# A change to a kernel

A Trainium2 kernel in raw Bass. Each change is traced through the code before it is run; then its result is given, and at the end why.

## The inputs

From the reference program:

~~~python
kernel_name = 'mk_conv_attn_hybrid_d2_conv_nchw256_r2_5ba38e'
~~~

The reference program's inputs, by name, type and shape:

~~~text
x: float32 [2, 128, 32, 32]
L0_conv_wq: float32 [128, 128]
L0_conv_bq: float32 [128]
L0_conv_wk: float32 [128, 128]
L0_conv_bk: float32 [128]
L0_conv_wv: float32 [128, 128]
L0_conv_bv: float32 [128]
L0_conv_gamma: float32 [128]
L0_conv_beta: float32 [128]
L1_attn_Wqkv: float32 [128, 3072]
L1_attn_bqkv: float32 [3072]
L1_attn_W0: float32 [1024, 128]
L1_attn_b0: float32 [128]
L1_ffn_Wr: float32 [128, 8]
L1_ffn_br: float32 [8]
L1_ffn_W1: float32 [8, 128, 256]
L1_ffn_b1: float32 [8, 256]
L1_ffn_W2: float32 [8, 256, 128]
L1_ffn_b2: float32 [8, 128]
L1_ffn_gamma: float32 [128]
L1_ffn_beta: float32 [128]
~~~

## The kernel

This version passes the check below. Parts that the changes do not touch are left out, as marked.

~~~python
from contextlib import ExitStack
import concourse.bass as bass
from concourse import mybir
F32 = mybir.dt.float32
BF16 = mybir.dt.bfloat16
F32R = mybir.dt.float32r
U32 = mybir.dt.uint32
ALU = mybir.AluOpType
ACT = mybir.ActivationFunctionType
AX_X = mybir.AxisListType.X
P = 128
NEG = -1.0e30
BIG = 3.0e38
BAND_KEYS = 362
def build(nc, t):
    x_in, out = t["x"], t["out"]
    B, C, H, W = x_in.shape
    HW = H * W
    N = B * HW
    assert C == P and W == 32 and B == 2
    GN_SIZE = C // 32
    BAND = BAND_KEYS
    KEYS = 3 * P
    BLOCKS = HW // P
    RUN = 16
    LINES = HW // RUN
    SHEARED = HW + RUN * RUN
    BUFS = 4
    D = C
    HEADS = t["L1_attn_Wqkv"].shape[1] // (3 * D)
    GROUP_AT = [0]
    for r in range(3):
        GROUP_AT.append(GROUP_AT[-1] + (HW - r + 2) // 3)
    SCORE_SCALE = float(D) ** -0.5
    TILES = HW // P
    PER_IMAGE = TILES
    E = t["L1_ffn_Wr"].shape[1]
# ... lines 38 to 54 left out
    with ctx:
        def sb(name, shape, dt=F32):
            return ctx.enter_context(nc.sbuf_tensor(name, shape, dt))
        def sem(name):
            return ctx.enter_context(nc.semaphore(name))
        ps = ctx.enter_context(nc.psum_tensor("ps", [P, 8 * 512], F32))
        def bank(n, lo=0, hi=512, rows=P):
            return ps[0:rows, n * 512 + lo:n * 512 + hi]
        def slot(n, lo=0, hi=1024):
            return ps[:, n * 1024 + lo:n * 1024 + hi]
        ident = sb("ident", [P, P])
        ident_b = sb("ident_b", [P, P], BF16)
# ... lines 67 to 70 left out
        head_sel = sb("head_sel", [9 * HEADS, HEADS, P], BF16)
# ... lines 72 to 76 left out
        NROWS = NVEC + E * FC + E
        NCOLS = NROWS + 3 * HEADS
        cols = sb("cols", [P, NCOLS])
        VEC = {n: cols[:, i:i + 1] for i, n in enumerate(
            ["L0_conv_bq", "L0_conv_bk", "L0_conv_bv", "L0_conv_gamma", "L0_conv_beta",
             "L1_attn_b0", "L1_ffn_gamma", "L1_ffn_beta"])}
        b1_all = cols[:, NVEC:NVEC + E * FC].rearrange("p (e f) -> p e f", f=FC)
        b2_all = cols[:, NVEC + E * FC:NROWS]
        bqkv = cols[:, NROWS:NCOLS].rearrange("p (j h) -> p j h", j=3)
        wqkv = sb("wqkv", [P, HEADS, 3, D])
        bqkv_q = sb("bqkv_q", [P, 3, HEADS])
        w0 = sb("w0", [P, HEADS, D])
# ... lines 89 to 93 left out
        centred = xq
        with ExitStack() as conv_only:
            conv_k_hi, conv_k_lo = (
                conv_only.enter_context(nc.sbuf_tensor(n, [P, 2, HW], F32R)) for n in ("conv_k_hi", "conv_k_lo"))
        squares = sb("squares", [P, N])
        xn = sb("xn", [P, N])
        queries_full = xq[:, 0:HW]
        vtok = sb("vtok", [P, 2, BLOCKS, C])
        conv_e = sb("conv_e", [P, 2, SHEARED])
        conv_o = conv_e[:, :, :].rearrange("p b n -> p (b n)")[:, 0:N]
        x1 = sb("x1", [P, N])
        ROWS = N // P
        mean_window = sb("mean_window", [P, 2 * ROWS - 1])
        row_sel = sb("row_sel", [ROWS, ROWS, P])
        rstd = sb("rstd", [ROWS, 2, P])
        norm_eps = sb("norm_eps", [P, 1])
        st = sb("st", [P, 64])
        bn6 = sb("bn6", [P, 6, 6])
# ... lines 112 to 117 left out
        with ExitStack() as middle:
            kT_hi, kT_lo, qT_hi, qT_lo = (
                middle.enter_context(nc.sbuf_tensor(n, [P, 2, HW], F32R)) for n in ("kT_hi", "kT_lo", "qT_hi", "qT_lo"))
        with ExitStack() as values_phase:
            t1, _, xs = (values_phase.enter_context(nc.sbuf_tensor(n, shape, F32)) for n, shape in (
# ... lines 123 to 132 left out
        with ExitStack() as key_input:
            xk = key_input.enter_context(nc.sbuf_tensor("xk", [P, 2, HW], F32))
# ... lines 135 to 140 stand in the diff
        diag_junk = sb("diag_junk", [P, P])
        diag_all = sb("diag_all", [P, HEADS * 2 * TILES])
# ... lines 143 to 148 left out
        vb = sb("vb", [P, 3, HEADS])
        vb_rest = sb("vb_rest", [P, 3, HEADS])
        vb3 = sb("vb3", [P, 3, 3, 3, HEADS], BF16)
# ... lines 152 to 164 stand in the diff
        b2sum = sb("b2sum", [P, 2])
        rt = sb("rt", [P, 12, 2, E])
# ... lines 167 to 170 left out
        hid = conv_o[:, :].rearrange("p (n f c) -> p n f c", n=2, f=FC)
        tokens_out = xv[:, :, :].rearrange("p b n -> p (b n)")
# ... lines 173 to 180 stand in the diff
        gn_stats, gn_apart, gn_square, gn_var, gn_root, gn_rstd = (sem(n) for n in (
            "gn_stats", "gn_apart", "gn_square", "gn_var", "gn_root", "gn_rstd"))
        ws_ready = [sem(f"ws_ready{b}") for b in range(2)]
        cb_ps, cb_sb = (sem(n) for n in ("cb_ps", "cb_sb"))
        k_ps, k_sb, k_lo_sb, q_ps, q_sb, q_lo_sb, v_ps, v_sb = (sem(n) for n in (
            "k_ps", "k_sb", "k_lo_sb", "q_ps", "q_sb", "q_lo_sb", "v_ps", "v_sb"))
# ... lines 187 to 195 stand in the diff
            return {n: sem(f"ln{k}_{n}") for n in (
                "mean", "centred", "square", "var", "sqrt", "rstd", "spread", "out")}
        LN = [ln_sems(k) for k in range(3)]
        k_hi, k_split, q_hi, q_full, q_split = (sem(n) for n in ("k_hi", "k_split", "q_hi", "q_full", "q_split"))
        job_ps, exp_done, tile_maxed = (sem(n) for n in ("job_ps", "exp_done", "tile_maxed"))
        bq_ready = sem("bq_ready")
        a_exp, a_sum, a3_ready, aT_ps, aT_sb = (sem(n) for n in ("a_exp", "a_sum", "a3_ready", "aT_ps", "aT_sb"))
        xv_ready = sem("xv_ready")
        ab_ps, xs_sb, xs_used = (sem(n) for n in ("ab_ps", "xs_sb", "xs_used"))
        t1_ready, t1_beta = sem("t1_ready"), sem("t1_beta")
        mb_ready, lg_ps, r_in, r_exp = (sem(n) for n in ("mb_ready", "logits_ps", "r_in", "r_exp"))
        idx_ready, w1_ready, w2_ready = sem("idx_ready"), sem("w1_ready"), sem("w2_ready")
        h_ps, h_full, h_sb, h_lo, y_ps, u_ready = (sem(n) for n in (
# ... lines 209 to 215 stand in the diff
        CHUNKS = HW // 512
        def score_bank(n):
# ... lines 218 to 220 left out
        def conv_at(step, lag):
            return step - lag if 0 <= step - lag < CONV_TILES else None
# ... lines 223 to 232 left out
        def sheared(b, i):
            start = conv_e[:, b, i * P:i * P + P]
            return bass.AP(tensor=start.tensor, offset=start.offset,
                           ap=[list(start.ap[0]), [RUN, P // RUN], [RUN + 1, RUN]])
        THIRDS = ((0, 22, 0), (22, 43, 2), (43, 64, 1))
        UNITS = 2 * HEADS
        SLOTS = 4
        def unit(u):
            return u // HEADS, u % HEADS
        def unit_jobs(u):
            jobs = []
# ... lines 244 to 254 stand in the diff
            return JOB_AT[job] % SLOTS
        SUMS_SLOT = (1, 0)
        block = ctx.enter_context(nc.Block())
        @block.sync
        def _(sp):
            for b in range(2):
                sp.dma_start(xq[:, b * HW:(b + 1) * HW], t["x_queries"][:, b, :]).then_inc(xq_in[b], 16)
# ... lines 262 to 267 stand in the diff
            sp.dma_start(w1[:, :, :], t["L1_ffn_W1"].rearrange("e c f -> c e f")).then_inc(ffn_in, 16)
            sp.dma_start(w2[:, :, :, :],
                         t["L1_ffn_W2"].rearrange("e (g f) c -> f e g c", f=P)).then_inc(ffn_in, 16)
            sp.dma_start(wr[:, :], t["L1_ffn_Wr"]).then_inc(ffn_in, 16)
            sp.dma_start(br[:, :], t["L1_ffn_br"].rearrange("(a e) -> a e", a=1)).then_inc(ffn_in, 16)
            of = out.rearrange("b c h w -> c b (h w)")
            for n in range(4):
                sp.wait_ge(out_ready, n + 1)
                b, half = n // 2, n % 2
                sp.dma_start(of[:, b, half * 512:(half + 1) * 512],
                             conv_o[:, n * 512:(n + 1) * 512]).then_inc(out_sem, 16)
            sp.wait_ge(out_sem, 64)
        @block.gpsimd
        def _(pool):
            g = nc.gpsimd
            count = [0]
            def step(inst):
                inst.then_inc(pool_step, 1)
                count[0] += 1
                pool.wait_ge(pool_step, count[0])
# ... lines 288 to 308 left out
            for part in range(3):
                inst = g.affine_select(out=head_sel[:, :, :], in_=head_sel[:, :, :], compare_op=ALU.not_equal,
# ... lines 311 to 314 left out
                else:
                    inst.then_inc(consts, 1)
            g.memset(probs[:, :, BAND:KEYS], 0.0).then_inc(zeroed, 1)
            g.memset(conv_e[:, :, :], 0.0).then_inc(zeroed, 1)
            pool.wait_ge(conv_w_in, 16)
            pool.wait_ge(gn_rstd, 4)
            g.tensor_scalar(conv_ws[:, 1, 1:3, :], conv_wT[:, 1:3, :], st[:, 23:24], 1.0, ALU.mult, ALU.mult)\
                .then_inc(ws_ready[1], 1)
            g.tensor_scalar(conv_ws[:, 1, 0, :], conv_wT[:, 0, :], st[:, 23:24], -1.0, ALU.mult, ALU.mult)\
# ... lines 324 to 329 stand in the diff
                    g.tensor_copy(vb3[:, :, part, copy, :], src[:, :, :]).then_inc(vb3_ready, 1)
                pool.wait_ge(vb3_ready, 3 * part + 3)
                if rest is not None:
                    step(g.tensor_tensor(rest[:, :, :], src[:, :, :], vb3[:, :, part, 0, :], ALU.subtract))
            def queries_remainder(u):
                pool.wait_ge(q_full, 3 * u + 3)
                g.tensor_tensor(qT_lo[:, u % 2, :], queries_full, qT_hi[:, u % 2, :].bitcast(F32), ALU.subtract)\
                    .then_inc(q_split, 1)
# ... lines 338 to 344 stand in the diff
                            g.tensor_copy(xv[:, image, lo:hi], xn[:, tok:tok + hi - lo]).then_inc(xv_ready, 1)
            for c in range(4):
                pool.wait_ge(xn_hi_ready, c + 1)
                at = slice(c * 512, (c + 1) * 512)
                g.tensor_tensor(xn_lo[:, at], xn[:, at], xn_hi[:, at].bitcast(F32), ALU.subtract)\
# ... lines 350 to 362 left out
        def _(act):
# ... lines 364 to 368 left out
            def load_table(function):
                n = probes[0]
                probes[0] += 1
                a.activation(table_probe[:, n:n + 1], ones[:, 0:1], function)
# ... lines 373 to 406 left out
            for s in range(CONV_STEPS):
                n = conv_at(s, LAG_T)
                if n is not None:
                    act.wait_ge(ct_ps, n + 1)
                    a.copy(probsT[:, n % BUFS, :], bank(out_bank(n), 0, KEYS)).then_inc(ct_sb, 1)
                n = conv_at(s, 0)
                if n is not None:
                    act.wait_ge(cm_sb, n + 1)
                    a.activation(probs[:, n % BUFS, 0:BAND], probs[:, n % BUFS, 0:BAND], ACT.Exp,
                                 bias=negmax[:, n % BUFS:n % BUFS + 1], scale=-1.0,
                                 accum_out=psums[:, n % BUFS:n % BUFS + 1]).then_inc(ce_sb, 1)
                n = conv_at(s, LAG_V)
                if n is not None:
# ... lines 420 to 424 left out
                    a.activation(sheared(b, i), bank(out_bank(n), KEYS, 512).rearrange("p (j r) -> p j r", r=RUN),
                                 ACT.Identity, bias=conv_b[:, 2, b:b + 1]).then_inc(cx_sb, 1)
                if s in STEP_JOB:
# ... lines 428 to 453 stand in the diff
                             ACT.Square).then_inc(LN[k]["square"], 1)
            def root(k, n, var_bank):
# ... lines 456 to 468 stand in the diff
                act.wait_ge(job_ps, JOB_AT["keys", u, 0] + 1)
                for lo, hi, j, _ in groups(1, b):
                    a.activation(kT_hi[:, u % 2, lo:hi], slot(job_slot(("keys", u, 0)), lo, hi), ACT.Identity,
                                 bias=bqkv[:, j, h:h + 1]).then_inc(k_hi, 1)
            def evacuate_queries(u):
                b, h = unit(u)
# ... lines 475 to 480 stand in the diff
                                     bias=bqkv_q[:, j, h:h + 1], scale=SCORE_SCALE).then_inc(signal, 1)
            def exponential(u, n):
# ... lines 483 to 486 left out
                a.activation(exps[:, n % 2, :], slot(job_slot(("score", u, n))), ACT.Exp,
                             bias=nmax_all[:, col:col + 1], accum_out=sum_all[:, col:col + 1]).then_inc(exp_done, 1)
            def weights_exponential(b):
                act.wait_ge(a_sum, b + 1)
                at = slice(b * HEADS * TILES, (b + 1) * HEADS * TILES)
                a.activation(a_all[:, at], a_rest[:, at], ACT.Exp).then_inc(a_exp, 1)
            def take_turned(b, n):
                if b:
                    act.wait_ge(aT_ps, 1)
                else:
                    act.wait_ge(job_ps, JOB_AT["turned", 0, 0] + 1)
# ... lines 498 to 503 stand in the diff
                        evacuate_keys(u + 1)
                    if n == 1 and u + 1 < UNITS:
                        evacuate_queries(u + 1)
# ... lines 507 to 513 stand in the diff
            load_table(ACT.Sqrt)
            def add_beta(b):
                act.wait_ge(t1_ready, 3 * b + 3)
                at = slice(b * HW, (b + 1) * HW)
                a.activation(x1[:, at], t1[:, at], ACT.Identity, bias=VEC["L1_ffn_beta"]).then_inc(t1_beta, 1)
            def round_tokens(c):
                act.wait_ge(LN[1]["out"], c + 1)
                a.copy(xn_hi[:, c * 512:(c + 1) * 512], xn[:, c * 512:(c + 1) * 512]).then_inc(xn_hi_ready, 1)
            square(1, 0)
            square(1, 1)
            root(1, 0, 2)
            add_beta(0)
            square(1, 2)
            square(1, 3)
            root(1, 1, 4)
            load_table(ACT.Exp)
            round_tokens(0)
            round_tokens(1)
            add_beta(1)
            round_tokens(2)
            round_tokens(3)
            for n, (src, e_at, col) in enumerate((
# ... lines 536 to 567 left out
        def _(pe):
# ... lines 569 to 602 left out
            def taken(kind, c):
                pe.wait_ge({"k": k_lo_sb, "q": q_lo_sb, "v": v_sb}[kind], c + 1)
# ... lines 605 to 627 left out
            for s in range(CONV_STEPS):
# ... lines 629 to 649 left out
                if n is not None:
# ... lines 651 to 662 left out
                    last.then_inc(ct_ps, 1)
                n = conv_at(s, LAG_V)
                if n is not None:
# ... lines 666 to 668 left out
                    for k in range(3):
                        last = mm(bank(out_bank(n), KEYS, 512), vtok[:, b, (i + k) % BLOCKS, :],
                                  probsT[:, n % BUFS, k * P:(k + 1) * P], start=(k == 0), stop=(k == 2))
                    last.then_inc(co_ps, 1)
                step_job(s)
                if s == 0:
# ... lines 675 to 700 stand in the diff
            def variances(k, part, n, c):
                chunks = LN_PARTS[k][part]
                pe.wait_ge(LN[k]["square"], c + 1)
                for i in range(4 * c, 4 * c + 4):
                    last = mm(bank(n, 0, P, rows=ROWS), mean_window[:, ROWS - 1 - i:2 * ROWS - 1 - i],
                              squares[:, i * P:(i + 1) * P], start=i == 4 * chunks[0],
                              stop=i == 4 * chunks[-1] + 3)
                if c == chunks[-1]:
                    last.then_inc(LN[k]["var"], 1)
            def spread(k, c, n):
                part = [c in chunks for chunks in LN_PARTS[k]].index(True)
                pe.wait_ge(LN[k]["rstd"], part + 1)
                for i in range(4 * c, 4 * c + 4):
                    last = mm(bank(n, i % 4 * P, (i % 4 + 1) * P), row_sel[:, i, :], rstd[:, part, :],
# ... lines 715 to 742 stand in the diff
                kind, u, n = JOBS[g - SLOTS]
                if kind == "score":
                    pe.wait_ge(exp_done, u * TILES + n + 1)
                elif kind == "keys":
# ... lines 747 to 752 stand in the diff
                b, h = unit(u)
                section = 1 if kind == "keys" else 0
                slot_free(JOB_AT[kind, u, 0])
                for at, n, j, tok in segments(section, b):
                    last = mm(slot(job_slot((kind, u, 0)), at, at + n), wqkv[:, h, j, :], xn[:, tok:tok + n],
                              start=True, stop=True)
                last.then_inc(job_ps, 1)
            def scores(u, tile):
# ... lines 761 to 766 left out
                for half in range(2):
                    at = slice(half * 512, (half + 1) * 512)
# ... lines 769 to 771 left out
                    last = mm(tgt, keys_lo, qT_hi[:, u % 2, at], start=False, stop=True)
                last.then_inc(job_ps, 1)
            def turn(b, n, signal):
                pe.wait_ge(a3_ready, 3 * b + 3)
                tgt = bank(n, rows=9 * HEADS).bitcast(BF16)
                for i in range(TILES):
                    last = nc.tensor.transpose(tgt[:, i * P:(i + 1) * P],
# ... lines 779 to 791 stand in the diff
                else:
                    project(kind, u)
            def value_biases(b):
                opened = set()
                for at, n, j, _ in segments(2, b):
                    first = at // 512 not in opened
                    opened.add(at // 512)
                    mm(slot(SUMS_SLOT[b], at, at + n), vbT[:, j, :], aT[:, b, at:at + n], start=first, stop=False,
                       skip_group_check=True)
            def broadcast(u):
                b, h = unit(u)
                if u >= 2:
                    pe.wait_ge(xs_sb, u - 1)
                for half in range(2):
                    last = mm(slot(2 + u % 2, half * 512, (half + 1) * 512), head_sel[:, h, :],
                              aT[:, b, half * 512:(half + 1) * 512], start=True, stop=True)
                last.then_inc(ab_ps, 1)
            def value_products(u):
                b, h = unit(u)
                pe.wait_ge(xs_sb, u + 1)
                for at, n, j, _ in segments(2, b):
                    last = mm(slot(SUMS_SLOT[b], at, at + n), fold[:, h, j, :], xs[:, u % 2, at:at + n],
                              start=False, stop=False, skip_group_check=True)
                last.then_inc(xs_used, 1)
# ... lines 816 to 822 left out
            for u in range(UNITS):
# ... lines 824 to 830 left out
                if u == 3:
                    pe.wait_ge(exp_done, UNITS * TILES)
                    turn(1, 2 * SUMS_SLOT[1], aT_ps)
                if u == 11:
                    pe.wait_ge(t1_ready, 3)
                    channel_means(1, 0, t1, "mean", 2)
                    channel_means(1, 1, t1, "mean", 3)
                if u == 14:
                    pe.wait_ge(LN[1]["centred"], 2)
                    variances(1, 0, 2, 0)
                    variances(1, 0, 2, 1)
            spread(1, 0, 2)
            spread(1, 1, 3)
            pe.wait_ge(t1_ready, 6)
            channel_means(1, 2, t1, "mean", 0)
            channel_means(1, 3, t1, "mean", 1)
            variances(1, 1, 4, 2)
            variances(1, 1, 4, 3)
            spread(1, 2, 5)
            spread(1, 3, 6)
            pe.wait_ge(ffn_in, 64)
            for c in range(4):
                pe.wait_ge(mb_ready, c + 1)
                b = c // 2
                mm(bank(2, b * E, (b + 1) * E), mbb[:, c, :], wr[:, :], start=c % 2 == 0, stop=False)
                if c % 2:
                    last = mm(bank(2, b * E, (b + 1) * E), ones[0:1, :], br[:, :], start=False, stop=True)
            last.then_inc(lg_ps, 1)
            def hidden(n):
                b, half, k = n // 4, n // 2 % 2, n % 2
# ... lines 861 to 864 left out
                at = slice((n // 2) * 512, (n // 2 + 1) * 512)
                for f in range(FC):
# ... lines 867 to 870 left out
                    mm(tgt, w1_lo[:, b, k, of], xn_hi[:, at], start=False, stop=True).then_inc(h_ps, 1)
# ... lines 872 to 910 left out
        def _(dve):
            v = nc.vector
            count = [0]
            def step(inst):
                inst.then_inc(dve_step, 1)
                count[0] += 1
                dve.wait_ge(dve_step, count[0])
# ... lines 918 to 1019 left out
            channel_stats(1, 768, 896, 15)
            channel_stats(1, 896, HW, 16)
# ... lines 1022 to 1045 stand in the diff
                                ALU.subtract).then_inc(LN[k]["centred"], 1)
            def reciprocals(k, n):
                dve.wait_ge(LN[k]["sqrt"], n + 1)
                v.reciprocal(rstd[:, n, :], rstd[:, n, :]).then_inc(LN[k]["rstd"], 1)
            def normalise(k, c, spread_bank, out_to, sums=None):
                dve.wait_ge(LN[k]["spread"], c + 1)
                at = slice(c * 512, (c + 1) * 512)
                if sums is None:
                    inst = v.tensor_tensor(out_to[:, at], centred[:, at], bank(spread_bank), ALU.mult)
                else:
                    inst = v.tensor_tensor_reduce(out=out_to[:, at], in0=bank(spread_bank), in1=centred[:, at],
# ... lines 1057 to 1069 stand in the diff
                for lo, hi, j, _ in groups(1, b):
                    inst = v.scalar_tensor_tensor(kT_lo[:, u % 2, lo:hi], slot(job_slot(("keys", u, 0)), lo, hi),
                                                  bqkv[:, j, h:h + 1], kT_hi[:, u % 2, lo:hi].bitcast(F32),
                                                  ALU.add, ALU.subtract)
                inst.then_inc(k_split, 1)
            def maximum(u, tile):
                col = u * TILES + tile
                place = job_slot(("score", u, tile))
                dve.wait_ge(job_ps, JOB_AT["score", u, tile] + 1)
# ... lines 1079 to 1103 left out
            def weights_next(b, n, whole, rest):
                dve.wait_ge(a3_ready, 3 * b + n)
                step(v.tensor_tensor(by_tile(rest, b), by_tile(whole, b),
                                     a3[:, b * TILES:(b + 1) * TILES, 0, n - 1, :], ALU.subtract))
                weights_part(b, n, rest)
            keys_remainder(0)
            for u in range(UNITS):
                for n in range(TILES):
# ... lines 1112 to 1117 stand in the diff
                        weights_first(0)
                    if (u, n) == (HEADS, 6):
                        weights_next(0, 1, a_all, a_rest)
                    if (u, n) == (HEADS, 7):
                        weights_next(0, 2, a_rest, a_all)
            dve.wait_ge(xv_ready, 6)
            def scale_tokens(u):
                b, h = unit(u)
                dve.wait_ge(ab_ps, u + 1)
                if u >= 2:
                    dve.wait_ge(xs_used, u - 1)
                v.tensor_tensor(xs[:, u % 2, :], xv[:, b, :], slot(2 + u % 2), ALU.mult).then_inc(xs_sb, 1)
            def add_values(b, r):
                if r == 0:
                    dve.wait_ge(xs_used, (b + 1) * HEADS)
                lo, hi = GROUP_AT[r], GROUP_AT[r + 1]
                v.scalar_tensor_tensor(t1[:, b * HW + r:(b + 1) * HW:3], slot(SUMS_SLOT[b], lo, hi),
                                       VEC["L1_attn_b0"], x1[:, b * HW + r:(b + 1) * HW:3], ALU.add, ALU.add)\
                    .then_inc(t1_ready, 1)
            for u in range(UNITS):
# ... lines 1138 to 1144 left out
                    weights_next(1, 2, a_rest, a_all)
                if 9 <= u <= 11:
                    add_values(0, u - 9)
                if u in (13, 14):
                    dve.wait_ge(t1_ready, 3)
                    centre(1, u - 13, t1, u - 11)
            reciprocals(1, 0)
            for r in range(3):
                add_values(1, r)
            normalise(1, 0, 2, xn, mb[:, 0:1])
            normalise(1, 1, 3, xn, mb[:, 1:2])
            dve.wait_ge(t1_ready, 6)
            centre(1, 2, t1, 0)
            centre(1, 3, t1, 1)
            def chunk_mean(c):
                dve.wait_ge(LN[1]["out"], c + 1)
                v.tensor_scalar(mbb[:, c, :], ones[:, :], mb[:, c:c + 1], 1.0 / HW, ALU.mult, ALU.mult)\
                    .then_inc(mb_ready, 1)
            chunk_mean(0)
            chunk_mean(1)
            reciprocals(1, 1)
            normalise(1, 2, 5, xn, mb[:, 2:3])
            normalise(1, 3, 6, xn, mb[:, 3:4])
            chunk_mean(2)
            chunk_mean(3)
            def softmax_input(src, col):
                v.tensor_reduce(rs_[:, col, :], src, AX_X, ALU.max, negate=True).then_inc(r_in, 1)
            def softmax_output(n, e_at, out_at, col):
                dve.wait_ge(r_exp, n)
                step(v.reciprocal(rs_[:, col + 1, :], rs_[:, col, :]))
                for b in range(2):
                    v.tensor_scalar(rt[:, out_at, b, :], rt[:, e_at, b, :], rs_[:, col + 1, b:b + 1], None,
                                    ALU.mult).then_inc(dve_step, 1)
# ... lines 1178 to 1262 left out
def kernel(**inputs):
# ... lines 1264 to 1274 left out
    _, _, h, w = inputs["x"].shape
    hw = h * w
    place = np.arange(hw)
    of_query = (48 * (place // 16) + 49 * (place % 16)) % hw
    turned = np.empty(hw, dtype=np.int64)
# ... lines 1280 to 1290 left out
    heads = inputs["L1_attn_Wqkv"].shape[1] // (3 * 128)
    vectors = [inputs[n][None] for n in ("L0_conv_bq", "L0_conv_bk", "L0_conv_bv", "L0_conv_gamma", "L0_conv_beta",
                                         "L1_attn_b0", "L1_ffn_gamma", "L1_ffn_beta")]
# ... lines 1294 to 1299 stand in the diff
        "x_keys": inputs["x"].reshape(2, 128, hw)[:, :, of_key].transpose(1, 0, 2),
        "conv_wT": np.stack([inputs[f"L0_conv_{n}"].T for n in ("wq", "wk", "wv")], axis=1),
        "band": np.where(np.stack(pieces, axis=1), 0.0, -NEG).astype(ml_dtypes.bfloat16),
    }
    for name, a in layouts.items():
        arrays[f"laid_{name}"] = np.ascontiguousarray(a)
        tensors[name] = nc.dram_tensor(f"laid_{name}", a.shape, mybir.dt.from_np(a.dtype), kind="ExternalInput").ap()
# ... lines 1307 to 1309 left out
~~~

## The check

Each version is built for the chip and then run in the instruction-level simulator with its race detector on. The run must end, and the outputs must be finite and agree with the reference within bounds. A version can fail by a data race, a semaphore race, a deadlock, NaN or inf, wrong values, a read of memory that it has not written, or a refusal by the build. The simulator fills memory that was never written with NaN and refuses most reads of bytes that still belong to an earlier tile. The race detector takes semaphore waits and drains, with what follows from them, as order. Queue order serves between TensorE's matmuls and transposes, except in the row-tile case below; on another engine it does not order a compute instruction's write after an earlier compute instruction's read, whatever the distance. It also counts as data races, when nothing orders them, two engines on one PSUM bank and 32-partition quadrant, reads included; two matmuls from different row tiles of one tiling mode into one bank and quadrant; and two Pool instructions in which different Q7 cores both read or both write the same 16 partitions, the cores being counted from each operand's start partition. A wait on an engine's compute instruction covers its earlier compute instructions. Most reads of SBUF or PSUM bytes last written under another tensor's name are refused, padding included.

## Change 1, to the kernel above

~~~diff
--- before.py
+++ after.py
@@ -135,6 +135,7 @@
         fold = sb("fold", [P, HEADS, 3, D])
         with ExitStack() as conv_mask:
             band = conv_mask.enter_context(nc.sbuf_tensor("band_sb", [P, PER_IMAGE, BAND], BF16))
+            wvT = conv_mask.enter_context(nc.sbuf_tensor("wvT", [P, HEADS, 3, C], F32))
         xn_hi = sb("xn_hi", [P, N], F32R)
         xn_lo = sb("xn_lo", [P, N], F32R)
         exps = sb("exps", [P, 2, HW], BF16)
@@ -152,13 +153,8 @@
         vbT = sb("vbT", [9 * HEADS, 3, P], BF16)
         xv = sb("xv", [P, 2, HW])
         FOLD_BANKS = 3 * HEADS // 4
-        FOLD_AT = (5, 7, 6, 5, 7, 6)
-        def wvT(n):
-            place = xv[:, :, :].rearrange("p b n -> p (b n)") if n < 4 else \
-                vtok[:, :, :, :].rearrange("p b n c -> p (b n c)")[:, 0:N]
-            return place[:, n % 4 * 512:(n % 4 + 1) * 512]
-        def wvT_block(n):
-            return wvT(n // 4)[:, n % 4 * D:(n % 4 + 1) * D]
+        FOLD_AT = (6, 7, 1, 2, 6, 7)
+        VB_BANK = 0
         fold_flat = fold[:, :, :, :].rearrange("p h j d -> p (h j d)")
         mb = sb("mb", [P, 4])
         mbb = sb("mbb", [P, 4, P])
@@ -173,8 +169,8 @@
         xq_in, xk_in = ([sem(f"{n}_landed{b}") for b in range(2)] for n in ("xq", "xk"))
         x_in_sem = sem("x_landed")
         mask_in = sem("mask_landed")
-        conv_w_in, cols_in, wqkv_in, w0_in, ffn_in = (sem(n) for n in (
-            "conv_w_landed", "cols_landed", "wqkv_landed", "w0_landed", "ffn_landed"))
+        conv_w_in, cols_in, wqkv_in, wvT_in, w0_in, ffn_in = (sem(n) for n in (
+            "conv_w_landed", "cols_landed", "wqkv_landed", "wvT_landed", "w0_landed", "ffn_landed"))
         out_sem = sem("out_stored")
         consts, ident_made = sem("consts"), sem("ident_made")
         pool_step, dve_step = sem("pool_step"), sem("dve_step")
@@ -187,9 +183,9 @@
         zeroed, folded = sem("zeroed"), sem("folded")
         cs_ps, cg_sb, cm_sb, ce_sb, cr_sb, cn_sb, ct_ps, ct_sb, co_ps, cx_sb = (
             sem(n) for n in ("cs_ps", "cg_sb", "cm_sb", "ce_sb", "cr_sb", "cn_sb", "ct_ps", "ct_sb", "co_ps", "cx_sb"))
-        bn_eps, bn_root = (sem(n) for n in ("bn_eps", "bn_root"))
-        bn_aff, bn_relu, x1_ready = sem("bn_aff"), sem("bn_relu"), sem("x1_ready")
-        f_T_ps, f_T_sb, f_m_ps, f_m_sb = (sem(n) for n in ("fold_T_ps", "fold_T_sb", "fold_m_ps", "fold_m_sb"))
+        bn_stats, bn_root = (sem(n) for n in ("bn_stats", "bn_root"))
+        bn_aff, bn_relu, bn_scaled, x1_ready = (sem(n) for n in ("bn_aff", "bn_relu", "bn_scaled", "x1_ready"))
+        f_m_ps, f_m_sb = (sem(n) for n in ("fold_m_ps", "fold_m_sb"))
         vb3_ready, norm_consts = sem("vb3_ready"), sem("norm_consts")
         vb_ps, vb_sb, vbT_ps, vbT_sb = (sem(n) for n in ("vb_ps", "vb_sb", "vbT_ps", "vbT_sb"))
         def ln_sems(k):
@@ -209,7 +205,7 @@
             "h_ps", "h_full", "h_sb", "h_lo", "y_ps", "u_ready"))
         xn_hi_ready, xn_lo_ready = sem("xn_hi_ready"), sem("xn_lo_ready")
         out_ready = sem("out_ready")
-        LN_PARTS = [((0, 1, 2, 3),), ((0, 1), (2, 3)), ((0, 1, 2), (3,))]
+        LN_PARTS = [((0, 1), (2, 3)), ((0, 1), (2, 3)), ((0, 1, 2), (3,))]
         CONV_TILES = N // P
         LAG_T, LAG_V = 2, 3
         CONV_STEPS = CONV_TILES + LAG_V
@@ -244,11 +240,12 @@
             for n in range(TILES):
                 if n == 1 and u + 1 < UNITS:
                     jobs += [("keys", u + 1, 0), ("queries", u + 1, 0)]
-                if (u, n) == TURN_AT:
-                    jobs.append(("turned", 0, 0))
+                for kind, at in EXTRA_AT.items():
+                    if at == (u, n):
+                        jobs.append((kind, 0, 0))
                 jobs.append(("score", u, n))
             return jobs
-        TURN_AT = (HEADS + 1, 4)
+        EXTRA_AT = {"spread": (0, 4), "biases": (1, 4), "turned": (HEADS + 1, 4)}
         JOBS = [("queries", 0, 0), ("keys", 0, 0)] + [job for u in range(UNITS) for job in unit_jobs(u)]
         JOB_AT = {job: g for g, job in enumerate(JOBS)}
         def job_slot(job):
@@ -262,6 +259,7 @@
                 sp.dma_start(xk[:, b, :], t["x_keys"][:, b, :]).then_inc(xk_in[b], 16)
             sp.wait_ge(xq_in[1], 16)
             sp.dma_start(wqkv[:, :, :, :], t["qkv_weights"]).then_inc(wqkv_in, 16)
+            sp.dma_start(wvT[:, :, :, :], t["qkv_weights_T"]).then_inc(wvT_in, 16)
             sp.dma_start(w0[:, :, :], t["L1_attn_W0"].rearrange("(d h) c -> d h c", h=HEADS)).then_inc(w0_in, 16)
             sp.dma_start(x[:, :].rearrange("p (b n) -> p b n", b=2), x_in.rearrange("b c h w -> c b (h w)"))\
                 .then_inc(x_in_sem, 16)
@@ -324,6 +322,11 @@
                 .then_inc(ws_ready[1], 1)
             pool.wait_ge(cols_in, 16)
             g.tensor_scalar(bqkv_q[:, :, :], bqkv[:, :, :], SCORE_SCALE, None, ALU.mult).then_inc(bq_ready, 1)
+            pool.wait_ge(bn_aff, 1)
+            pool.wait_ge(folded, 2)
+            for lo, hi, _ in THIRDS:
+                third = conv_e[:, 1, lo * RUN:hi * RUN]
+                g.tensor_scalar(third, third, st[:, 30:31], st[:, 31:32], ALU.mult, ALU.add).then_inc(bn_scaled, 1)
             pool.wait_ge(vb_sb, 1)
             for part, (src, rest) in enumerate(((vb, vb_rest), (vb_rest, vb), (vb, None))):
                 for copy in range(3):
@@ -338,7 +341,6 @@
             for u in range(UNITS):
                 queries_remainder(u)
                 if u == 1:
-                    pool.wait_ge(f_m_ps, FOLD_BANKS)
                     pool.wait_ge(LN[0]["out"], 4)
                     for image in range(2):
                         for lo, hi, _, tok in groups(2, image):
@@ -428,26 +430,22 @@
                     if STEP_JOB[s] == ("k", CHUNKS):
                         act.wait_ge(cb_sb, 6)
                     take_job(*STEP_JOB[s])
-            load_table(ACT.Sqrt)
-            def take_transposed(first, end):
-                for n in range(first, end):
-                    act.wait_ge(f_T_ps, n + 1)
-                    a.copy(wvT(n), bank(n)).then_inc(f_T_sb, 1)
-            def take_folded(first, end):
-                for n in range(first, end):
-                    act.wait_ge(f_m_ps, n + 1)
-                    a.copy(fold_flat[:, n * 512:(n + 1) * 512], bank(FOLD_AT[n])).then_inc(f_m_sb, 1)
-            take_transposed(0, 2)
-            act.wait_ge(bn_eps, 1)
-            a.activation(st[:, 26:27], st[:, 26:27], ACT.Sqrt).then_inc(bn_root, 1)
-            take_transposed(2, 4)
+                if s == CONV_TILES:
+                    load_table(ACT.Sqrt)
+            def take_folded(n):
+                act.wait_ge(f_m_ps, n + 1)
+                a.copy(fold_flat[:, n * 512:(n + 1) * 512], bank(FOLD_AT[n])).then_inc(f_m_sb, 1)
+            take_folded(0)
+            take_folded(1)
+            act.wait_ge(bn_stats, 1)
+            a.activation(st[:, 26:27], st[:, 25:26], ACT.Sqrt, bias=norm_eps[:, :]).then_inc(bn_root, 1)
             act.wait_ge(bn_aff, 1)
             act.wait_ge(folded, 2)
-            for b in range(2):
-                for lo, hi, _ in THIRDS:
-                    a.activation(conv_e[:, b, lo * RUN:hi * RUN], conv_e[:, b, lo * RUN:hi * RUN], ACT.Relu,
-                                 scale=st[:, 30:31], bias=st[:, 31:32]).then_inc(bn_relu, 1)
-            take_transposed(4, FOLD_BANKS)
+            for lo, hi, _ in THIRDS:
+                third = conv_e[:, 0, lo * RUN:hi * RUN]
+                a.activation(third, third, ACT.Relu, scale=st[:, 30:31], bias=st[:, 31:32]).then_inc(bn_relu, 1)
+            take_folded(2)
+            take_folded(3)
             def square(k, c):
                 act.wait_ge(LN[k]["centred"], c + 1)
                 a.activation(squares[:, c * 512:(c + 1) * 512], centred[:, c * 512:(c + 1) * 512],
@@ -456,13 +454,14 @@
                 act.wait_ge(LN[k]["var"], n + 1)
                 a.activation(rstd[:, n, :], bank(var_bank, 0, P, rows=ROWS), ACT.Sqrt, bias=norm_eps[0:ROWS, :])\
                     .then_inc(LN[k]["sqrt"], 1)
-            for c in range(4):
-                square(0, c)
-            take_folded(0, 2)
             act.wait_ge(norm_consts, 3)
-            root(0, 0, 4)
+            square(0, 0)
+            square(0, 1)
+            root(0, 0, 7)
+            square(0, 2)
+            square(0, 3)
+            root(0, 1, 0)
             load_table(ACT.Exp)
-            take_folded(2, FOLD_BANKS)
             act.wait_ge(bq_ready, 1)
             def evacuate_keys(u):
                 b, h = unit(u)
@@ -475,6 +474,8 @@
                 act.wait_ge(job_ps, JOB_AT["queries", u, 0] + 1)
                 if u:
                     act.wait_ge(q_split, u)
+                else:
+                    act.wait_ge(LN[0]["out"], 2)
                 for dst, signal in ((qT_hi[:, u % 2, :], q_hi), (queries_full, q_full)):
                     for lo, hi, j, _ in groups(0, b):
                         a.activation(dst[:, lo:hi], slot(job_slot(("queries", u, 0)), lo, hi), ACT.Identity,
@@ -498,6 +499,8 @@
                 a.copy(aT[:, b, :], bank(n, rows=9 * HEADS).bitcast(BF16)[:, 0:HW]).then_inc(aT_sb, 1)
             evacuate_queries(0)
             evacuate_keys(0)
+            take_folded(4)
+            take_folded(5)
             for u in range(UNITS):
                 for n in range(TILES):
                     if n == 0 and u + 1 < UNITS:
@@ -507,7 +510,7 @@
                     exponential(u, n)
                     if (u, n) == (HEADS, 4):
                         weights_exponential(0)
-                    if (u, n) == TURN_AT:
+                    if (u, n) == EXTRA_AT["turned"]:
                         take_turned(0, 2 * job_slot(("turned", 0, 0)))
             weights_exponential(1)
             take_turned(1, 2 * SUMS_SLOT[1])
@@ -675,26 +678,24 @@
                     pe.wait_ge(ws_ready[1], 2)
                     for j in (1, 0, 2):
                         mean_shift(1, j)
-            pe.wait_ge(wqkv_in, 16)
-            pe.wait_ge(cx_sb, N // P)
-            for n in range(3 * HEADS):
-                last = nc.tensor.transpose(bank(n // 4, n % 4 * D, (n % 4 + 1) * D), wqkv[:, n // 3, n % 3, :],
-                                           ident[:, :])
-                if n % 4 == 3:
-                    last.then_inc(f_T_ps, 1)
             pe.wait_ge(w0_in, 16)
+            pe.wait_ge(cols_in, 16)
+            pe.wait_ge(cm_sb, CONV_TILES)
             for h in range(HEADS):
-                last = mm(bank(6, 3 * h, 3 * h + 3), w0[:, h, :], bqkv[:, :, h], start=True, stop=True)
+                last = mm(bank(VB_BANK, 3 * h, 3 * h + 3), w0[:, h, :], bqkv[:, :, h], start=True, stop=True)
             last.then_inc(vb_ps, 1)
             def fold_products(n):
-                if n == 2:
-                    pe.wait_ge(vb_sb, 1)
-                elif n > 2:
-                    pe.wait_ge(f_m_sb, n - 2)
+                if n >= 4:
+                    pe.wait_ge(f_m_sb, n - 3)
                 for m in range(4 * n, 4 * n + 4):
-                    last = mm(bank(FOLD_AT[n], m % 4 * D, (m % 4 + 1) * D), wvT_block(m), w0[:, m // 3, :],
+                    last = mm(bank(FOLD_AT[n], m % 4 * D, (m % 4 + 1) * D), wvT[:, m // 3, m % 3, :], w0[:, m // 3, :],
                               start=True, stop=True)
                 last.then_inc(f_m_ps, 1)
+            pe.wait_ge(wvT_in, 16)
+            for job in (("q", 2 * CHUNKS - 1), ("v", 2 * CHUNKS - 1)):
+                taken(*job)
+            for n in range(4):
+                fold_products(n)
             def channel_means(k, c, source, name, n):
                 mm(bank(n), mean_w[:, :], source[:, c * 512:(c + 1) * 512], start=True, stop=True)\
                     .then_inc(LN[k][name], 1)
@@ -715,28 +716,24 @@
                               start=True, stop=True)
                 last.then_inc(LN[k]["spread"], 1)
             pe.wait_ge(norm_consts, 3)
-            for c in range(4):
-                pe.wait_ge(x1_ready, 3 * (c // 2 + 1))
-                pe.wait_ge(f_T_sb, c + 1)
-                channel_means(0, c, x1, "mean", c)
-            pe.wait_ge(f_T_sb, FOLD_BANKS)
-            fold_products(0)
-            fold_products(1)
-            for c in range(4):
-                variances(0, 0, 4, c)
-            fold_products(2)
-            fold_products(3)
-            pe.wait_ge(LN[0]["centred"], 4)
-            for c in range(4):
-                spread(0, c, c)
-            fold_products(4)
-            fold_products(5)
-            pe.wait_ge(vb3_ready, 9)
-            for j in range(3):
-                last = nc.tensor.transpose(bank(4, rows=9 * HEADS).bitcast(BF16)[:, j * P:(j + 1) * P],
-                                           vb3[:, j, :, :, :].rearrange("p q a h -> p (q a h)"), ident_b[:, :])
-            last.then_inc(vbT_ps, 1)
-            pe.wait_ge(LN[0]["out"], 4)
+            pe.wait_ge(cx_sb, CONV_TILES)
+            pe.wait_ge(x1_ready, 3)
+            channel_means(0, 0, x1, "mean", 3)
+            channel_means(0, 1, x1, "mean", 4)
+            pe.wait_ge(x1_ready, 6)
+            channel_means(0, 2, x1, "mean", 5)
+            pe.wait_ge(f_m_sb, 1)
+            channel_means(0, 3, x1, "mean", 6)
+            pe.wait_ge(f_m_sb, 2)
+            variances(0, 0, 7, 0)
+            variances(0, 0, 7, 1)
+            pe.wait_ge(vb_sb, 1)
+            variances(0, 1, 0, 2)
+            variances(0, 1, 0, 3)
+            pe.wait_ge(LN[0]["centred"], 2)
+            spread(0, 0, 3)
+            spread(0, 1, 4)
+            pe.wait_ge(LN[0]["sqrt"], 2)
             def slot_free(g):
                 if g < SLOTS:
                     return
@@ -747,6 +744,10 @@
                     pe.wait_ge(k_split, u + 1)
                 elif kind == "queries":
                     pe.wait_ge(q_full, 3 * u + 3)
+                elif kind == "spread":
+                    pe.wait_ge(LN[0]["out"], 4)
+                elif kind == "biases":
+                    pe.wait_ge(vbT_sb, 1)
                 else:
                     pe.wait_ge(aT_sb, 1)
             def project(kind, u):
@@ -779,13 +780,41 @@
                                                a3[:, b * TILES + i, :, :, :].rearrange("p q a h -> p (q a h)"),
                                                ident_b[:, :])
                 last.then_inc(signal, 1)
+            def spread_rest(n):
+                pe.wait_ge(LN[0]["rstd"], 2)
+                for i in range(8, 16):
+                    last = mm(bank(n + i // 4 - 2, i % 4 * P, (i % 4 + 1) * P), row_sel[:, i, :], rstd[:, 1, :],
+                              start=True, stop=True)
+                last.then_inc(job_ps, 1)
+            def turn_biases(n):
+                pe.wait_ge(vb3_ready, 9)
+                for j in range(3):
+                    last = nc.tensor.transpose(bank(n, rows=9 * HEADS).bitcast(BF16)[:, j * P:(j + 1) * P],
+                                               vb3[:, j, :, :, :].rearrange("p q a h -> p (q a h)"), ident_b[:, :])
+                last.then_inc(job_ps, 1)
+            pe.wait_ge(wqkv_in, 16)
+            pe.wait_ge(LN[0]["out"], 1)
+            pe.wait_ge(f_m_sb, 3)
             project("queries", 0)
+            pe.wait_ge(LN[0]["out"], 2)
+            pe.wait_ge(f_m_sb, 4)
             project("keys", 0)
-            pe.wait_ge(f_m_sb, FOLD_BANKS)
-            pe.wait_ge(vbT_sb, 1)
-            for kind, u, n in JOBS[2:]:
+            pe.wait_ge(LN[0]["centred"], 4)
+            fold_products(4)
+            fold_products(5)
+            for g, (kind, u, n) in enumerate(JOBS):
+                if g < 2:
+                    continue
+                if g == SLOTS - 1:
+                    pe.wait_ge(f_m_sb, FOLD_BANKS)
                 if kind == "score":
                     scores(u, n)
+                elif kind == "spread":
+                    slot_free(g)
+                    spread_rest(2 * (g % SLOTS))
+                elif kind == "biases":
+                    slot_free(g)
+                    turn_biases(2 * (g % SLOTS))
                 elif kind == "turned":
                     slot_free(JOB_AT[kind, u, n])
                     turn(0, 2 * job_slot((kind, u, n)), job_ps)
@@ -1022,24 +1051,29 @@
             fold_sheared(1)
             channel_stats(1, 0, 256, 16)
             dve.wait_ge(dve_step, count[0])
-            step(v.bn_aggr(st[:, 24:26], bn6[:, :, :]))
-            v.tensor_scalar(st[:, 26:27], st[:, 25:26], 1e-5, None, ALU.add).then_inc(bn_eps, 1)
+            v.bn_aggr(st[:, 24:26], bn6[:, :, :]).then_inc(bn_stats, 1)
+            dve.wait_ge(bn_stats, 1)
+            step(v.tensor_scalar(st[:, 27:28], st[:, 24:25], -1.0, None, ALU.mult))
             dve.wait_ge(bn_root, 1)
-            step(v.reciprocal(st[:, 26:27], st[:, 26:27]))
-            step(v.tensor_tensor(st[:, 30:31], st[:, 26:27], VEC["L0_conv_gamma"], ALU.mult))
-            step(v.tensor_tensor(st[:, 27:28], st[:, 24:25], st[:, 30:31], ALU.mult))
-            v.tensor_tensor(st[:, 31:32], VEC["L0_conv_beta"], st[:, 27:28], ALU.subtract).then_inc(bn_aff, 1)
+            step(v.reciprocal(st[:, 28:29], st[:, 26:27]))
+            step(v.tensor_tensor(st[:, 30:31], st[:, 28:29], VEC["L0_conv_gamma"], ALU.mult))
+            v.scalar_tensor_tensor(st[:, 31:32], st[:, 30:31], st[:, 27:28], VEC["L0_conv_beta"], ALU.mult, ALU.add)\
+                .then_inc(bn_aff, 1)
             dve.wait_ge(vb_ps, 1)
-            v.tensor_copy(vb[:, :, :], bank(6, 0, 3 * HEADS).rearrange("p (h j) -> p j h", j=3)).then_inc(vb_sb, 1)
+            v.tensor_copy(vb[:, :, :], bank(VB_BANK, 0, 3 * HEADS).rearrange("p (h j) -> p j h", j=3)).then_inc(vb_sb, 1)
             dve.wait_ge(x_in_sem, 16)
             for b in range(2):
                 for n, (lo, hi, first) in enumerate(THIRDS):
                     x_at, x1_at = (whole[:, b * HW:(b + 1) * HW].rearrange("p (j r) -> p j r", r=RUN)[:, first::3, :]
                                    for whole in (x, x1))
-                    dve.wait_ge(bn_relu, 3 * b + n + 1)
-                    v.tensor_tensor(x1_at, x_at,
-                                    conv_e[:, b, lo * RUN:hi * RUN].rearrange("p (j r) -> p j r", r=RUN),
-                                    ALU.add).then_inc(x1_ready, 1)
+                    third = conv_e[:, b, lo * RUN:hi * RUN].rearrange("p (j r) -> p j r", r=RUN)
+                    if b == 0:
+                        dve.wait_ge(bn_relu, n + 1)
+                        inst = v.tensor_tensor(x1_at, x_at, third, ALU.add)
+                    else:
+                        dve.wait_ge(bn_scaled, n + 1)
+                        inst = v.scalar_tensor_tensor(x1_at, third, 0.0, x_at, ALU.max, ALU.add)
+                    inst.then_inc(x1_ready, 1)
             def centre(k, c, source, n):
                 dve.wait_ge(LN[k]["mean"], c + 1)
                 v.tensor_tensor(centred[:, c * 512:(c + 1) * 512], source[:, c * 512:(c + 1) * 512], bank(n),
@@ -1057,13 +1091,15 @@
                                                   scale=1.0, scalar=0.0, op0=ALU.mult, op1=ALU.add, accum_out=sums)
                 inst.then_inc(LN[k]["out"], 1)
             for c in range(4):
-                centre(0, c, x1, c)
+                centre(0, c, x1, 3 + c)
             reciprocals(0, 0)
-            for c in range(4):
-                normalise(0, c, c, xn)
-            dve.wait_ge(vbT_ps, 1)
-            v.tensor_copy(vbT[:, :, :], bank(4, rows=9 * HEADS).bitcast(BF16)[:, 0:3 * P]
-                          .rearrange("k (j p) -> k j p", j=3)).then_inc(vbT_sb, 1)
+            normalise(0, 0, 3, xn)
+            normalise(0, 1, 4, xn)
+            reciprocals(0, 1)
+            def turned_biases(n):
+                dve.wait_ge(job_ps, JOB_AT["biases", 0, 0] + 1)
+                v.tensor_copy(vbT[:, :, :], bank(n, rows=9 * HEADS).bitcast(BF16)[:, 0:3 * P]
+                              .rearrange("k (j p) -> k j p", j=3)).then_inc(vbT_sb, 1)
             def keys_remainder(u):
                 b, h = unit(u)
                 dve.wait_ge(k_hi, 3 * u + 3)
@@ -1112,6 +1148,15 @@
                     if n == 1 and u + 1 < UNITS:
                         keys_remainder(u + 1)
                     maximum(u, n)
+                    if (u, n) == EXTRA_AT["spread"]:
+                        dve.wait_ge(job_ps, JOB_AT["spread", 0, 0] + 1)
+                        place = 2 * job_slot(("spread", 0, 0))
+                        for c in (2, 3):
+                            at = slice(c * 512, (c + 1) * 512)
+                            v.tensor_tensor(xn[:, at], centred[:, at], bank(place + c - 2), ALU.mult)\
+                                .then_inc(LN[0]["out"], 1)
+                    if (u, n) == EXTRA_AT["biases"]:
+                        turned_biases(2 * job_slot(("biases", 0, 0)))
                     if (u, n) == (HEADS, 3):
                         weights_input(0)
                     if (u, n) == (HEADS, 5):
@@ -1294,6 +1339,7 @@
     vectors += [inputs["L1_ffn_b1"].reshape(-1, 128), inputs["L1_ffn_b2"],
                 inputs["L1_attn_bqkv"].reshape(3, 128, heads).transpose(0, 2, 1).reshape(-1, 128)]
     layouts = {
+        "qkv_weights_T": inputs["L1_attn_Wqkv"].reshape(128, 3, 128, heads).transpose(2, 3, 1, 0),
         "qkv_weights": inputs["L1_attn_Wqkv"].reshape(128, 3, 128, heads).transpose(0, 3, 1, 2),
         "columns": np.concatenate(vectors).T,
         "x_queries": inputs["x"].reshape(2, 128, hw)[:, :, of_query].transpose(1, 0, 2),
~~~

### Trace

1. Hunks in order.
- wvT, F32 [128,8,3,128], joins band in the conv_mask scope, under the later xn_hi/xn_lo/exps.
- The old wvT views over xv and vtok go. FOLD_AT becomes (6,7,1,2,6,7) and VB_BANK is 0.
- Semaphores: wvT_in, bn_stats and bn_scaled come; bn_eps, f_T_ps and f_T_sb go.
- LN_PARTS[0] is split in two.
- EXTRA_AT adds a "spread" job at (0,4) and a "biases" job at (1,4).
- SP gets the wvT DMA. Pool scales image 1 of conv_e and drops its f_m_ps wait before xv.
- ACT loads the Sqrt table at s==16, takes folds in a new order, relus only image 0, and roots in two parts.
- evacuate_queries(0) gains a wait on LN out 2.
- PE puts vb and folds first, then LN0, with the second half's spread as a job.
- DVE gets new batch-norm arithmetic, image 1's max/add, LN0 from banks 3..6, and late normalise and vbT.
- The host adds qkv_weights_T.

2. Sizes. Six FOLD_AT entries with FOLD_BANKS = 3*HEADS//4 give HEADS 8, UNITS 16, TILES 8. band takes 8*362*2 = 5792 bytes and wvT 12288, ending at 18080. The later xn_hi, xn_lo and exps take 8192+8192+4096 = 20480 from the same base. The peak does not grow, and diag_junk starts above wvT.

3. Is wvT overwritten while PE reads it? Blocks 16..23 lie at 13984..18080, under xn_lo and exps[0]. The first exps write is exponential(0,0) on ACT, queued after `take_folded(4)` and `take_folded(5)`, which wait f_m_ps 5 and 6; that count is incremented by the last fold matmul. xn_hi and xn_lo are written only in LN1. `pe.wait_ge(wvT_in, 16)` precedes the first read.

4. Contents. reshape(128,3,128,heads) is (c,j,d,h); transpose(2,3,1,0) gives (d,h,j,c). `wvT[:, m // 3, m % 3, :]` is [d,c] for head m//3 and third m%3, so the product with w0[:, h, :] is what the transposed wqkv block gave. Both operands are F32.

5. fold overlays xk. Could take_folded(0) hit a live xk? It waits f_m_ps 1, and PE's earlier projections are covered by that wait. The other consumers of conv inputs precede through `taken`. The scopes at lines 123-132 are left out; fold is live beside kT, so it and everything after it must already lie clear of the middle scope.

6. Batch norm. bn_aggr increments bn_stats; DVE waits and writes st27 = -mean. ACT takes sqrt(var + norm_eps) into st26. Then st28 = 1/st26, st30 = st28*gamma, st31 = st30*st27 + beta, each behind a step wait. The signs are right.

ACT now reads norm_eps before `act.wait_ge(norm_consts, 3)`. Is the write ordered? Its writer is in omitted lines. A DVE writer at or before line 1019 is covered by bn_stats. A Pool writer stands before the conv_e memset, since the printed Pool code afterwards has none, and ACT's conv_e writes must follow that memset. No printed line suggests an ACT writer. The eps value is also unseen, but it feeds a layer norm and a small difference would hardly show.

7. Image 1. Pool waits bn_aff 1 and folded 2, so DVE's statistics reads are finished, then scales three thirds in place (lines 0..22, 22..43, 43..64). DVE waits bn_scaled n+1 and computes max(third,0)+x, which equals the old relu plus add. Pool then waits vb_sb, which DVE issues before any bn_scaled wait, so there is no cycle.

8. PSUM after the convolution. vb goes to bank 0 after cm_sb 16; folds go to 6,7,1,2 after the last q and v jobs are taken; means go to 3,4,5 after cx_sb 16. score_bank, out_bank and the job banks are left out, but the waits suit scores in 0..2, outputs in 3..5 and jobs in 6,7. Mean 3 enters bank 6 after f_m_sb 1, variance part 0 bank 7 after f_m_sb 2, part 1 bank 0 after vb_sb. Spreads 0,1 re-enter 3,4 after centred 2. Every printed reuse has its reader's semaphore.

9. Does the LN0 order run? PE issues all four means before variances. ACT does folds 0,1, the root, three relus, folds 2,3, squares 0,1, root 0, squares 2,3, root 1. PE issued folds 0..3 before waiting on x1, so ACT's fold waits clear. Part 1 starts at i=8 and stops at 15; rows 0..7 hold zero and their root is just sqrt(eps), finite. DVE centres all four, then reciprocals(0,0), normalise 0 and 1, reciprocals(0,1). No circular wait.

10. Early projection. queries 0 uses banks 0,1: sqrt 2 frees bank 0 and f_m_sb 3 frees bank 1. The thirds put its tokens in about 0..341, chunk 0, so out 1 suffices. keys 0 uses banks 2,3: f_m_sb 4 and out 2; its tokens stay below 1024. Folds 4,5 use banks 6,7 after centred 4, with `f_m_sb, n - 3` giving 1 and 2; bank 7's variance was read before sqrt 2.

11. queries_full is xq[:,0:1024], the same bytes as centred chunks 0,1. Does ACT overwrite them too early? `act.wait_ge(LN[0]["out"], 2)` covers both DVE reads. ACT's own square reads are ordered through PE's square wait, the root, DVE, and that same wait. Chunks 2,3 lie at 1024..2047, untouched until LN1.

12. Job queue: g=0 queries0, 1 keys0, 2 score(0,0), 3 keys1, 4 queries1, 5..7 scores 1..3, 8 spread, 9..12 scores 4..7. g=2 uses banks 4,5, freed by out 2 and centred 4. g=3 uses 6,7 after f_m_sb 6, which ACT supplies before its unit loop.

g=8 waits q_full 6, then rstd 2, writing banks 0,1. DVE reads them after maximum(0,4), which needs only g=9, and raises out to 4. g=12 waits out 4, so DVE can reach it first. No deadlock.

13. "biases" at (1,4) waits vb3_ready 9, which Pool raises before its first queries_remainder. DVE copies vbT after maximum(1,4); the job four places later waits vbT_sb, long before value_biases. Pool's xv copy waits out 4 and no longer shares bytes with wvT. Projections of image 1 tokens begin with unit 8 and are later than the out 4 wait.

14. Table: s==16 follows the last Exp step (s=15); steps 16..18 use copy and Identity. st27 and st28 are scratch in the printed lines.

15. Weighing. No fault was followed to failure. The riskiest new access is the early overwrite of centred by queries_full, closed by `act.wait_ge(LN[0]["out"], 2)`; the remaining doubts are the omitted norm_eps writer and bank map. A pass is forecast.

Verdict before the run: it passes the check (chance of passing: 83 in 100).

### Result

The version failed with a data race.

~~~text
PsumBankConflict: PSUM bank conflict (core 0): PE WRITE(ps) and the earlier DVE READ(ps) both use PSUM bank 2, partitions 0-31, and nothing orders them: the earlier instruction is DVE instruction #577 and engine PE is only synchronized with DVE instructions through #573.
Prior Instruction I-3964 : DVE TensorReduce wait:S[job_ps]>=162 out=[dt.float32@nmax_all_set+126:[[128, 128], [1, 1]]] in=[dt.float32@ps_set+1024:[[4096, 128], [1, 1024]]] op=AluOpType.max axis=AxisListType.X negate=True  update:S[tile_maxed]++1
Current Instruction I-2709 :  PE Matmult wait:S[exp_done]>=125 out=[dt.float32@ps_set+1024:[[4096, 128], [1, 342]]] in=[dt.bfloat16@aT_set:[[2048, 72], [1, 342]], dt.bfloat16@vbT_set+128:[[384, 72], [1, 128]]] start_tensor_calc=True stop_tensor_calc=False tile_size=(128, 128) tile_position=(0, 0) 
~~~

## Trying a fix

The DVE read is `maximum(15, 6)`: column 126 and `job_ps` 162 give job 161, slot 1, banks 2 and 3. The PE write is `value_biases(0)` into `SUMS_SLOT[0]`, also slot 1, after `exp_done` 125, which covers only (15,4). The old queue had 161 jobs, with (15,4) last in slot 1. The two `EXTRA_AT` entries "spread" and "biases" make it 163, so the last four scores take slots 3, 0, 1, 2. `broadcast(0)` in slot 2 now meets (15,7) likewise. The stale count likely stands in left-out lines. A repair has to order all fixed-slot writes after the last scores' readers. One wait for all exponentials, straight after the job loop, serves both; renumbering the slots would touch many later banks.

~~~diff
--- before.py
+++ after.py
@@ -821,4 +821,5 @@
                 else:
                     project(kind, u)
+            pe.wait_ge(exp_done, UNITS * TILES)
             def value_biases(b):
                 opened = set()
~~~

All 128 exponentials follow their maxima, so the wait orders PE after both readers of every score slot before any fixed-slot write. No deadlock is expected: every score job is already issued, and neither the ACT nor the DVE score loop needs a value product. Banks, space and increments stay as they were. The remaining risk is a second fault in the later phases that this race hid, such as a left-out line with another stale assumption. Chance of passing: 88 in 100.

The patched version passed the check.

The run bears out that waiting for all exponentials after the job loop orders these writes; the patched version was not run on a chip. It adds slightly more order than needed: `value_biases(0)` needs count 127, so its overlap with the last exponential is given up. `broadcast(0)` needs 128, and the write of slot 3 by `broadcast(1)` comes behind it in PE's queue. Waits of 127 in `value_biases` for image 0 and 128 in `broadcast(0)` would be narrower. No printed wait gives 125, as the last `slot_free` waits for 124, so the stale count stands in left-out lines; how it is written there is not shown.

## Why change 1 failed

The race check counts two engines on one PSUM bank and quadrant, reads included, unless a wait orders them. The Trainium skill's PSUM page agrees: an overlapping TensorE write and VectorE read there raise an error and spoil data. Before the change the slot's last score was one that the wait covered. On a chip the write could also replace scores before they are read; no chip run was made.

The trace in hindsight. Step 12 went wrong by stopping early. It numbered g = 0 to 12 correctly, closed with "No deadlock", and never ran the last trips, though the two new jobs change every later `JOB_AT[job] % SLOTS`. Step 8 examined PSUM only around the first layer norm, so its sentence "Every printed reuse has its reader's semaphore" was too wide. Step 13 named `value_biases` only as coming long after the wait on `vbT_sb`. No step checked the fixed slots of `SUMS_SLOT`, `value_biases`, `broadcast` or `scale_tokens`, which stand outside the diff; that they still matched the tail was assumed.

Printed code showed the mismatch of slots. In the failing version `pe.wait_ge(exp_done, UNITS * TILES)` stands, in the printed lines, only at `u == 3`, a hint that the earlier writes wait for less than all scores. The literal 125 itself is known from the message. The patched version puts the same wait right after the job loop.

In step 15, "No fault was followed to failure" held only for the places visited. The step was wrong to call the early overwrite of `centred` the riskiest new access and to forecast a pass, and its list of remaining doubts missed the end of the job queue. The early numbers recounted in step 12 (g = 8 in banks 0 and 1, `q_full` 6) are right.

To carry over. When jobs are added to a queue whose PSUM slot is the job index modulo the slot count, recompute the slots of the last jobs and compare them with every fixed slot, and every wait, of the phase that takes the banks over.
